# Three-layer mean-aggregation graph network over normalised features of 100000 nodes

A Trainium2 kernel in raw Bass, and a series of changes to it. Each change is traced through the code, then its result is given.

The kernel normalises the node features into `h0_dram` and then runs three graph layers, each walking 392 pairs of 128-node tiles through `pipeline`, with peeled steps around a hardware loop and four buffer slots. Per pair, the gpsimd engine gathers neighbour rows into `nbr`, the scalar and vector engines split them into `nbr_hi` and `nbr_lo` where a layer uses the split, and the tensor engine sums them with one-hot `select` matrices. Layer 0 carries ones in `nbr` columns `D:D_ONES`, so column `D` of the sums counts edges; layers 0 and 1 then transpose and apply dense products in split precision. The engines run separate instruction streams that only explicit semaphores order, and many buffers are parts of one `layer_mem` tensor. A run-time flag selects a `general` pass that sums edges one step at a time when it is set.

## The inputs

The reference program's inputs, by name, type and shape:

~~~text
x: float32 [100000, 128]
src: int32 [150000]
dst: int32 [150000]
L0_gnn_ws0: float32 [128, 256]
L0_gnn_wn0: float32 [128, 256]
L0_gnn_b0: float32 [256]
L0_gnn_ws1: float32 [256, 256]
L0_gnn_wn1: float32 [256, 256]
L0_gnn_b1: float32 [256]
L0_gnn_ws2: float32 [256, 128]
L0_gnn_wn2: float32 [256, 128]
L0_gnn_b2: float32 [128]
~~~

## The kernel

This version passes the check below. Parts that the changes do not touch are left out, as marked.

~~~python
import concourse.bass as bass
from concourse import mybir
from contextlib import ExitStack
FP32 = mybir.dt.float32
FP32R = mybir.dt.float32r
BF16 = mybir.dt.bfloat16
I32 = mybir.dt.int32
ALU = mybir.AluOpType
ACT = mybir.ActivationFunctionType
AX = mybir.AxisListType
P = 128
N_NODES = 100000
N_EDGES = 150000
D = 128
H = 256
PAIR = 2 * P
SLOTS = 4
PAIRS = -(-N_NODES // (PAIR * SLOTS)) * SLOTS
TILES = 2 * PAIRS
N_PAD = TILES * P
GROUP = 4 * P
GROUPS = N_PAD // GROUP
CHUNKS = 7
TP = TILES // CHUNKS
ROW = 120
ROWS = N_EDGES // ROW
WROWS = 3
WIN = WROWS * ROW
EP = 125
EW = N_EDGES // EP
SENTINEL = 1 << 20
EPS = 1e-5
NORM_SLOTS = 7
NORM_BEFORE_KEYS = 3
NORM_AFTER_KEYS = NORM_BEFORE_KEYS + P // 8
D_ONES = D + 2
L1_SPLIT = 1
LAYER_MEM = 5 * CHUNKS * WIN
class Step:
    def __init__(self, use, slot, total, looped, slots):
        self.use, self.slot, self.total, self.looped, self.slots = use, slot, total, looped, slots
        self.n = use * slots + slot if not looped or slot else use * slots
        self.half = slot % 2
    def back(self, lag):
        at = self.slot - lag
        rounds = at // self.slots
        return Step(self.use + rounds if rounds else self.use, at % self.slots, self.total, self.looped, self.slots)
    def live(self):
        return self.looped or 0 <= self.n < self.total
    def has(self, earlier):
        return self.looped or self.n >= earlier
def peeled(step, first, last, total, slots=SLOTS):
    for n in range(first, last):
        step(Step(n // slots, n % slots, total, False, slots))
def looped(eng, step, first_use, last_use, total, slots=SLOTS):
    with eng.Fori(first_use, last_use) as i:
        for slot in range(slots):
            step(Step(i, slot, total, True, slots))
def pipeline(eng, step, total, lag, rounds=2, slots=SLOTS):
    assert lag < rounds * slots and total % slots == 0
    peeled(step, 0, rounds * slots, total, slots)
    looped(eng, step, rounds, total // slots, total, slots)
    peeled(step, total, total + lag, total, slots)
def build(nc, x, src, dst, ws0, wn0, b0, ws1, wn1, b1, ws2, wn2, b2, out):
    h0_dram = nc.dram_tensor("h0_rows", [N_PAD, D], FP32).ap()
    p_dram = nc.dram_tensor("p_rows", [N_PAD, H], FP32).ap()
    q_dram = nc.dram_tensor("q_rows", [N_PAD, H], FP32).ap()
    z_dram = nc.dram_tensor("z_rows", [N_PAD, D], FP32).ap()
    h0_sums = nc.dram_tensor("h0_sums", [N_PAD, D], FP32).ap()
    p_sums = nc.dram_tensor("p_sums", [N_PAD, H], FP32).ap()
    z_sums = nc.dram_tensor("z_sums", [N_PAD, D], FP32).ap()
    y_dram = nc.dram_tensor("y_rows", [N_PAD, D], FP32).ap()
    samples_dram = nc.dram_tensor("dst_samples", [EP, EW // ROW], FP32).ap()
    degree_dram = nc.dram_tensor("general_degrees", [N_PAD, 1], FP32).ap()
# ... lines 75 to 78 left out
    with ExitStack() as ctx:
        def sb(name, shape, dt=FP32):
            return ctx.enter_context(nc.sbuf_tensor(name, shape, dt))
        def sem(name):
            return ctx.enter_context(nc.semaphore(name))
        def sems(name, n=SLOTS):
            return [sem(f"{name}{i}") for i in range(n)]
# ... lines 86 to 109 left out
        taken = [0]
        def part(a, b):
            at = taken[0]
            taken[0] += a * b
            assert taken[0] <= LAYER_MEM
            return layer_mem[:, at:at + a * b].rearrange("p (a b) -> p a b", a=a)
# ... lines 116 to 152 left out
        own = [t[:, :].rearrange("p (j f) -> p j f", j=2) for t in loaded_rows]
        nbr = [part(2, H) for i in range(SLOTS)]
        nbr_hi = [sb(f"nbr_hi{i}", [P, 2, H], FP32R) for i in range(2)]
        nbr_lo = [sb(f"nbr_lo{i}", [P, 2, H], FP32R) for i in range(2)]
        gather_at = [sb(f"gather_at{i}", [P, 2], I32) for i in range(SLOTS)]
        select = [sb(f"select{i}", [P, 2, P], FP32R) for i in range(2)]
        degree = [sb(f"degree{i}", [P, 2]) for i in range(2)]
        own_scaled = [part(2, D) for i in range(2)]
        agg = [part(2, H) for i in range(2)]
        cat_hi = [sb(f"cat_hi{i}", [P, 2, PAIR], FP32R) for i in range(2)]
        cat_lo = [sb(f"cat_lo{i}", [P, 2, PAIR], FP32R) for i in range(2)]
        h1 = [part(2, PAIR) for i in range(2)]
        hid_hi = [sb(f"hid_hi{i}", [P, 2, PAIR], FP32R) for i in range(2)]
        hid_lo = [sb(f"hid_lo{i}", [P, 2, PAIR], FP32R) for i in range(2)]
        p_out = [t[:, :].rearrange("p (j f) -> p j f", j=2) for t in stored_rows]
        q_out = [part(2, H) for i in range(SLOTS)]
        z_out = [part(2, D) for i in range(SLOTS)]
        y_out = [part(2, D) for i in range(SLOTS)]
        x_in = [part(2, D) for i in range(SLOTS)]
        y_plus_sums = [part(2, D) for i in range(2)]
        src_all = win_src_mem[0:EP, 0:EW]
        ge_base = keys_t
        ge_taken = [0]
        def ge_part(rows, width):
            at = ge_taken[0]
            ge_taken[0] += width
            assert ge_taken[0] <= CHUNKS * WIN
            return wf_key_mem[0:rows, at:at + width]
        zero_rows = ge_part(P, 4 * H)
        ge_dst_b = ge_part(EP, EP)
        ge_same = ge_part(EP, EP)
        ge_before = ge_part(EP, EP)
# ... lines 185 to 196 left out
        ps = {k: [ctx.enter_context(nc.psum_tensor(f"ps_{k}{i}", [P, 512], FP32)) for i in range(2)]
# ... lines 198 to 206 left out
        faults_ready, faults_summed, flag_set = sem("faults_ready"), sem("faults_summed"), sem("flag_set")
        tables_ready = sem("tables_ready")
        nbr_cleared = sem("nbr_cleared")
        x_loaded, stats_done, moments_ready = sems("x_loaded", NORM_SLOTS), sem("stats_done"), sem("moments_ready")
        std_ready, recip_done, norm_ready = sem("std_ready"), sem("recip_done"), sem("norm_ready")
        h0_ready, h0_stored = sem("h0_ready"), sems("h0_stored", NORM_SLOTS)
        class Layer:
            def __init__(self, n):
                self.own_loaded = sems(f"own_loaded_{n}_")
                self.index_copied = sem(f"index_copied_{n}")
                self.gathered = sems(f"gathered_{n}_")
                self.selected = sem(f"selected_{n}")
                self.summed = sem(f"summed_{n}")
                self.rows_ready = sem(f"rows_ready_{n}")
                self.stored = sems(f"stored_{n}_")
                if n < 2:
                    self.nbr_hi_ready = sem(f"nbr_hi_ready_{n}")
                    self.nbr_split = sem(f"nbr_split_{n}")
                    self.agg_ready = sem(f"agg_ready_{n}")
                    self.turned = sem(f"turned_{n}")
                    self.hi_ready = sem(f"turned_hi_ready_{n}")
                    self.lo_ready = sem(f"turned_lo_ready_{n}")
                    self.dense_done = sem(f"dense_done_{n}")
                if n == 0:
                    self.own_scaled = sem("own_scaled_done")
# ... lines 232 to 241 left out
                if n == 2:
                    self.x_loaded = sems("x_in_loaded")
                    self.y_added = sem("y_added")
        sp_may_load = sem("sp_may_load")
        pool_may_go = sem("pool_may_go")
        L0, L1, L2 = Layer(0), Layer(1), Layer(2)
        ge_loaded, ge_zeroed = sem("ge_loaded"), sem("ge_zeroed")
        ge_dve, ge_spread, ge_turned, ge_index = sem("ge_dve"), sem("ge_spread"), sem("ge_turned"), sem("ge_index")
# ... lines 250 to 253 left out
        ge_nodes_set = sem("ge_nodes_set")
        def pair_rows(table, s):
            return table[bass.ds(s.n * PAIR, PAIR), :].rearrange("(j p) f -> p j f", p=P)
        def group_rows(table, s):
            return table[bass.ds(s.n * GROUP, GROUP), :].rearrange("(p j) f -> p j f", p=P)
        def sum_bank(layer, s):
            return (ps["agg"] + ps["hid"])[s.half if layer is L0 else s.slot][:, :]
        def out_bank(j):
            return ps["out"][j][:, :]
        def all_stored(eng, stored, per_slot):
            for one in stored:
                eng.wait_ge(one, per_slot * 16)
        SLOT_USES = PAIRS // SLOTS
        GENERAL = [(h0_dram, h0_sums, D), (p_dram, p_sums, H), (z_dram, z_sums, D)]
        ZERO_ROWS = 4 * P
        block = ctx.enter_context(nc.Block())
        @block.sync
        def _(sp):
# ... lines 272 to 289 left out
            for part in range(3):
                sp.dma_start(bias3[part:part + 1, :], bias_part[:, part, :]).then_inc(bias_moved, 16)
            def load_x(s):
                if not s.live():
# ... lines 294 to 299 left out
            def general(pass_no):
                table, sums, width = GENERAL[pass_no]
                with sp.If(sp.value_load(general_flag[0:1, 0:1], min_val=0, max_val=1) != 0):
                    if pass_no == 0:
                        sp.dma_start(src_all[:, :], src_flat).then_inc(ge_loaded, 16)
                        sp.wait_ge(ge_zero_made, 1)
                        sp.dma_start(degree_dram.rearrange("(a p c) o -> a p (c o)", a=1, p=P)[0],
                                     zero_rows[:, 0:TILES]).then_inc(ge_zeroed, 16)
                        sp.wait_ge(ge_zeroed, 16)
                    done = [1, 1 + GROUPS, 1 + 2 * GROUPS][pass_no]
                    with sp.Fori(0, GROUPS) as i:
                        sp.dma_start(sums[bass.ds(i * ZERO_ROWS, ZERO_ROWS), :]
                                     .rearrange("(p j) f -> p (j f)", p=P),
                                     zero_rows[:, 0:4 * width]).then_inc(ge_zeroed, 16)
                        sp.wait_ge(ge_zeroed, i * 16 + (done + 1) * 16)
                        sp.sem_inc(sp_may_load, 1)
                    sp.sem_inc(ge_cleared, 1)
                    if pass_no == 0:
                        sp.wait_ge(ge_put[0], 16 * 2 * EW)
                        sp.dma_start(ge_base[:, :], degree_dram.rearrange("(t p) o -> p (t o)", p=P),
                                     allow_slow_non_contiguous=True
                                     ).then_inc(ge_base_loaded, 16)
            def load_own(layer, table, width, s, freed):
                if not s.live():
                    return
                if s.has(SLOTS):
                    sp.wait_ge(freed, s.back(SLOTS).n + 1)
                    sp.sem_inc(sp_may_load, 1)
                sp.dma_start(own[s.slot][:, :, 0:width], pair_rows(table, s)).then_inc(layer.own_loaded[s.slot], 16)
            sp.wait_ge(flag_set, 1)
            all_stored(sp, h0_stored, GROUPS // NORM_SLOTS)
            general(0)
            pipeline(sp, lambda s: load_own(L0, h0_dram, D, s, L0.turned), PAIRS, 0)
            all_stored(sp, L0.stored, 2 * SLOT_USES)
            general(1)
            pipeline(sp, lambda s: load_own(L1, q_dram, H, s, L1.agg_ready), PAIRS, 0)
            all_stored(sp, L1.stored, 2 * SLOT_USES)
            general(2)
            def layer2_loads(s):
                if s.live() and s.has(SLOTS):
                    sp.wait_ge(L2.rows_ready, s.back(SLOTS).n + 1)
                    sp.sem_inc(sp_may_load, 1)
                sp.dma_start(own[s.slot][:, :, 0:D], pair_rows(y_dram, s)).then_inc(L2.own_loaded[s.slot], 16)
                sp.dma_start(x_in[s.slot][:, :, :], pair_rows(x, s)).then_inc(L2.x_loaded[s.slot], 16)
            pipeline(sp, layer2_loads, PAIRS, 0)
            all_stored(sp, L2.stored, SLOT_USES)
        @block.gpsimd
        def _(pool):
# ... lines 348 to 364 left out
            def general(pass_no):
                table, sums, width = GENERAL[pass_no]
                with pool.If(pool.value_load(general_flag[0:1, 0:1], min_val=0, max_val=1) != 0):
                    if pass_no == 0:
                        pool.memset(zero_rows[:, :], 0.0).then_inc(ge_zero_made, 1)
                        pool.iota(slot_index[:, :], pattern=[[P, TILES]], base=0, channel_multiplier=1
                                  ).then_inc(ge_index_set, 1)
                    pool.wait_ge(ge_cleared, pass_no + 1)
                    with_degree = pass_no == 0
                    puts = 2 if with_degree else 1
                    with pool.Fori(0, EW) as i:
                        pool.wait_ge(ge_index, i + (pass_no * EW + 1))
                        pool.sem_inc(pool_may_go, 1)
                        pool.indirect_dma_start(ge_msg[:, 0:width], None, table,
                                                bass.IndirectOffsetOnAxis(ge_src[:, :], axis=0),
                                                bounds_check=last_row, oob_is_err=False).then_inc(ge_fetched[pass_no], 16)
                        pool.indirect_dma_start(ge_cur[:, 0:width], None, sums,
                                                bass.IndirectOffsetOnAxis(ge_at[:, :], axis=0),
                                                bounds_check=last_row, oob_is_err=False).then_inc(ge_fetched[pass_no], 16)
                        if with_degree:
                            pool.indirect_dma_start(ge_deg[:, :], None, degree_dram,
                                                    bass.IndirectOffsetOnAxis(ge_at[:, :], axis=0),
                                                    bounds_check=N_PAD - 1, oob_is_err=False
                                                    ).then_inc(ge_fetched[pass_no], 16)
                        pool.wait_ge(ge_new_ready, i + (pass_no * EW + 1))
                        pool.sem_inc(pool_may_go, 1)
                        pool.indirect_dma_start(sums, bass.IndirectOffsetOnAxis(ge_put_at[:, :], axis=0),
                                                ge_new[:, 0:width], None,
                                                bounds_check=last_row, oob_is_err=False).then_inc(ge_put[pass_no], 16)
                        if with_degree:
                            pool.indirect_dma_start(degree_dram, bass.IndirectOffsetOnAxis(ge_put_at[:, :], axis=0),
                                                    ge_deg_new[:, :], None,
                                                    bounds_check=N_PAD - 1, oob_is_err=False).then_inc(ge_put[pass_no], 16)
                        pool.wait_ge(ge_put[pass_no], i * (16 * puts) + 16 * puts)
                        pool.sem_inc(pool_may_go, 1)
                    if pass_no == 0:
                        pool.wait_ge(ge_index_set, 1)
            def gathers(layer, table, width):
                def gather(s):
# ... lines 404 to 409 left out
                    for j in range(2):
                        pool.indirect_dma_start(nbr[s.slot][:, j, 0:width], None, table,
                                                bass.IndirectOffsetOnAxis(gather_at[s.slot][:, j:j + 1], axis=0),
                                                bounds_check=last_row, oob_is_err=False
                                                ).then_inc(layer.gathered[s.slot], 16)
                def step(s):
# ... lines 416 to 419 left out
                    if t.live():
                        pool.wait_ge(L0.h1_hi_ready, t.n + 1)
                        if t.has(2):
                            pool.wait_ge(L0.dense_done, t.back(2).n + 1)
                        pool.sem_inc(pool_may_go, 1)
                        pool.tensor_tensor(hid_lo[t.half][:, :, :], h1[t.half][:, :, :],
                                           hid_hi[t.half][:, :, :].bitcast(FP32), ALU.subtract
                                           ).then_inc(L0.h1_lo_ready, 1)
                if layer is L0:
                    pipeline(pool, step, PAIRS, 8, rounds=3)
                else:
                    pipeline(pool, step, PAIRS, 0)
            def gather_pass(layer, pass_no):
                table, sums, width = GENERAL[pass_no]
                with pool.If(pool.value_load(general_flag[0:1, 0:1], min_val=0, max_val=1) != 0):
                    gathers(layer, sums, width)
                with pool.Else():
                    gathers(layer, table, width)
            pool.wait_ge(flag_set, 1)
            pool.wait_ge(tables_ready, 1)
            for q in range(SLOTS):
                pool.memset(nbr[q][:, :, :], 0.0).then_inc(nbr_cleared, 1)
            pool.wait_ge(nbr_cleared, SLOTS)
            for q in range(SLOTS):
                pool.memset(nbr[q][:, :, D:D_ONES], 1.0).then_inc(nbr_cleared, 1)
            all_stored(pool, h0_stored, GROUPS // NORM_SLOTS)
            general(0)
            gather_pass(L0, 0)
            all_stored(pool, L0.stored, 2 * SLOT_USES)
            general(1)
            gather_pass(L1, 1)
            all_stored(pool, L1.stored, 2 * SLOT_USES)
            general(2)
            gather_pass(L2, 2)
        @block.scalar
        def _(act):
            act.wait_ge(const_made, 1)
            act.wait_ge(w_loaded, 16 * 9)
            act.activation(w_hi[:, :, :], weights[:, :, :], ACT.Copy).then_inc(w_hi_ready, 1)
            def norm_step(s):
# ... lines 460 to 471 left out
                if u.live():
                    act.wait_ge(h0_ready, u.n + 1)
                    act.dma_start(group_rows(h0_dram, u), norm_rows[u.slot][:, :, :]).then_inc(h0_stored[u.slot], 16)
            pipeline(act, norm_step, GROUPS, 2, slots=NORM_SLOTS)
            def nbr_hi_part(layer, s, tiles, width):
                if not s.live():
                    return
                act.wait_ge(layer.gathered[s.slot], (s.use + 1) * 32)
                if s.has(2):
                    act.wait_ge(layer.summed, s.back(2).n + 1)
                act.activation(nbr_hi[s.half][:, 0:tiles, 0:width], nbr[s.slot][:, 0:tiles, 0:width], ACT.Copy
                               ).then_inc(layer.nbr_hi_ready, 1)
            def layer0(first):
                nbr_hi_part(L0, first, 2, D_ONES)
                s = first.back(2)
                if s.live():
                    act.wait_ge(L0.own_loaded[s.slot], (s.use + 1) * 16)
                    act.wait_ge(L0.scale_ready, s.n + 1)
                    if s.has(2):
                        act.wait_ge(L0.agg_ready, s.back(2).n + 1)
                    for j in range(2):
                        last = act.activation(own_scaled[s.half][:, j, :], own[s.slot][:, j, 0:D], ACT.Copy,
                                              scale=self_scale[:, bass.ds(s.n * 2 + j, 1)])
                    last.then_inc(L0.own_scaled, 1)
                t = first.back(6)
                if t.live():
                    act.wait_ge(L0.dense_done, t.n + 1)
                    if t.has(SLOTS):
                        act.wait_ge(L0.stored[t.slot], t.use * 32)
                    for j in range(2):
                        last = act.activation(p_out[t.slot][:, j, :], out_bank(j)[:, 0:H], ACT.Copy)
                    last.then_inc(L0.p_ready, 1)
                t = first.back(3)
                if t.live():
                    act.wait_ge(L0.turned, t.n + 1)
                    if t.has(2):
                        act.wait_ge(L0.hid_done, t.back(2).n + 1)
                    act.activation(cat_hi[t.half][:, :, :], ps["turn"][t.half][:, :].rearrange("p (k n) -> p k n", k=2),
                                   ACT.Copy).then_inc(L0.hi_ready, 1)
                u = first.back(8)
                if u.live():
                    act.wait_ge(L0.rows_ready, u.n + 1)
                    act.dma_start(pair_rows(p_dram, u), p_out[u.slot][:, :, :]).then_inc(L0.stored[u.slot], 16)
                    act.dma_start(pair_rows(q_dram, u), q_out[u.slot][:, :, :]).then_inc(L0.stored[u.slot], 16)
                t = first.back(4)
                if t.live():
                    act.wait_ge(L0.hid_done, t.n + 1)
                    if t.has(2):
                        act.wait_ge(L0.h1_lo_ready, t.back(2).n + 1)
                    for m in range(2):
                        last = act.activation(h1[t.half][:, m, :], ps["hid"][t.half][:, m * PAIR:(m + 1) * PAIR],
                                              ACT.Relu, bias=b0_col[:, m:m + 1])
                    last.then_inc(L0.h1_made, 1)
            act.wait_ge(nbr_cleared, 2 * SLOTS)
            pipeline(act, layer0, PAIRS, 8, rounds=3)
            def layer1(first):
                nbr_hi_part(L1, first, L1_SPLIT, H)
                t = first.back(4)
                if t.live():
                    act.wait_ge(L1.dense_done, t.n + 1)
                    if t.has(SLOTS):
                        act.wait_ge(L1.stored[t.slot], t.use * 32)
                    act.activation(z_out[t.slot][:, :, :],
                                   ps["out"][t.half][:, :].rearrange("p (j f) -> p j f", j=2)[:, :, 0:D],
                                   ACT.Copy).then_inc(L1.z_ready, 1)
                u = first.back(6)
                if u.live():
                    act.wait_ge(L1.rows_ready, u.n + 1)
                    act.dma_start(pair_rows(z_dram, u), z_out[u.slot][:, :, :]).then_inc(L1.stored[u.slot], 16)
                    act.dma_start(pair_rows(y_dram, u), y_out[u.slot][:, :, :]).then_inc(L1.stored[u.slot], 16)
                t = first.back(2)
                if t.live():
                    act.wait_ge(L1.turned, t.n + 1)
                    if t.has(2):
                        act.wait_ge(L1.dense_done, t.back(2).n + 1)
                    act.activation(hid_hi[t.half][:, :, :], ps["turn"][t.half][:, :].rearrange("p (k n) -> p k n", k=2),
                                   ACT.Relu).then_inc(L1.hi_ready, 1)
            pipeline(act, layer1, PAIRS, 6, rounds=3)
            def layer2(s):
                u = s.back(1)
                if u.live():
                    act.wait_ge(L2.rows_ready, u.n + 1)
                    act.dma_start(pair_rows(out, u), y_out[u.slot][:, :, :]).then_inc(L2.stored[u.slot], 16)
            pipeline(act, layer2, PAIRS, 1)
        @block.vector
        def _(dve):
# ... lines 558 to 736 left out
            def copies_index(layer, s):
                if not s.live():
                    return
                if s.has(SLOTS):
                    dve.wait_ge(layer.gathered[s.slot], s.use * 32)
                dve.tensor_copy(gather_at[s.slot][:, :], slot_index[:, bass.ds(s.n * 2, 2)]
                                ).then_inc(layer.index_copied, 1)
            def selects(layer, s):
                if not s.live():
                    return
                if s.has(2):
                    dve.wait_ge(layer.summed, s.back(2).n + 1)
                for j in range(2):
                    last = dve.tensor_scalar(select[s.half][:, j, :], iota_row[:, :],
                                             slot_node[:, bass.ds(s.n * 2 + j, 1)], None, op0=ALU.is_equal)
                last.then_inc(layer.selected, 1)
            def nbr_lo_part(layer, s, tiles, width):
                if not s.live():
                    return
                dve.wait_ge(layer.nbr_hi_ready, s.n + 1)
                if s.has(2):
                    dve.wait_ge(layer.summed, s.back(2).n + 1)
                dve.tensor_tensor(nbr_lo[s.half][:, 0:tiles, 0:width], nbr[s.slot][:, 0:tiles, 0:width],
                                  nbr_hi[s.half][:, 0:tiles, 0:width].bitcast(FP32), ALU.subtract
                                  ).then_inc(layer.nbr_split, 1)
            def means(layer, s, width, added):
                dve.wait_ge(layer.summed, s.n + 1)
                if s.has(2):
                    dve.wait_ge(layer.turned, s.back(2).n + 1)
                for j in range(2):
                    last = dve.scalar_tensor_tensor(agg[s.half][:, j, 0:width],
                                                    sum_bank(layer, s)[:, j * H:j * H + width],
                                                    inv_degree[:, bass.ds(s.n * 2 + j, 1)],
                                                    added[:, j, 0:width], op0=ALU.mult, op1=ALU.add)
                last.then_inc(layer.agg_ready, 1)
            general(0)
            def layer0(first):
                copies_index(L0, first)
                selects(L0, first.back(4))
                nbr_lo_part(L0, first.back(4), 2, D_ONES)
                s = first.back(5)
                if s.live():
                    dve.wait_ge(L0.summed, s.n + 1)
                    two = bass.ds(s.n * 2, 2)
                    counts = sum_bank(L0, s).rearrange("p (j f) -> p j f", j=2)[:, :, D]
                    dve.scalar_tensor_tensor(degree[s.half][:, :], counts, fast[:, :], base_degree[:, two],
                                             op0=ALU.mult, op1=ALU.add).then_inc(L0.degree_done, 1)
                t = s.back(4)
                if t.live():
                    dve.wait_ge(L0.h1_made, t.n + 1)
                    if t.has(2):
                        dve.wait_ge(L0.dense_done, t.back(2).n + 1)
                    dve.tensor_copy(hid_hi[t.half][:, :, :], h1[t.half][:, :, :]).then_inc(L0.h1_hi_ready, 1)
                if s.live():
                    dve.wait_ge(L0.degree_done, s.n + 1)
                    dve.reciprocal(inv_degree[:, two], degree[s.half][:, :]).then_inc(L0.recip_done, 1)
                t = s.back(6)
                if t.live():
                    dve.wait_ge(L0.p_ready, t.n + 1)
                    if t.has(SLOTS):
                        dve.wait_ge(L0.stored[t.slot], t.use * 32)
                    for j in range(2):
                        last = dve.scalar_tensor_tensor(q_out[t.slot][:, j, :], p_out[t.slot][:, j, :],
                                                        self_scale[:, bass.ds(t.n * 2 + j, 1)],
                                                        out_bank(j)[:, H:2 * H], op0=ALU.mult, op1=ALU.add)
                    last.then_inc(L0.rows_ready, 1)
                if s.live():
                    dve.wait_ge(L0.recip_done, s.n + 1)
                    dve.tensor_scalar(self_scale[:, two], inv_degree[:, two], fast[:, :], None, op0=ALU.mult
                                      ).then_inc(L0.scale_ready, 1)
                t = s.back(1)
                if t.live():
                    dve.wait_ge(L0.own_scaled, t.n + 1)
                    means(L0, t, D, own_scaled[t.half])
                t = s.back(2)
                if t.live():
                    dve.wait_ge(L0.hi_ready, t.n + 1)
                    if t.has(2):
                        dve.wait_ge(L0.hid_done, t.back(2).n + 1)
                    dve.tensor_tensor(cat_lo[t.half][:, :, :], ps["turn"][t.half][:, :].rearrange("p (k n) -> p k n", k=2),
                                      cat_hi[t.half][:, :, :].bitcast(FP32), ALU.subtract).then_inc(L0.lo_ready, 1)
            dve.wait_ge(nbr_cleared, 2 * SLOTS)
            pipeline(dve, layer0, PAIRS, 11, rounds=4)
            general(1)
            def layer1(first):
                copies_index(L1, first)
                selects(L1, first.back(4))
                nbr_lo_part(L1, first.back(4), L1_SPLIT, H)
                s = first.back(5)
                t = s.back(2)
                if t.live():
                    dve.wait_ge(L1.hi_ready, t.n + 1)
                    if t.has(2):
                        dve.wait_ge(L1.dense_done, t.back(2).n + 1)
                    dve.scalar_tensor_tensor(hid_lo[t.half][:, :, :],
                                             ps["turn"][t.half][:, :].rearrange("p (k n) -> p k n", k=2), 0.0,
                                             hid_hi[t.half][:, :, :].bitcast(FP32), op0=ALU.max, op1=ALU.subtract
                                             ).then_inc(L1.lo_ready, 1)
                t = s.back(4)
                if t.live():
                    dve.wait_ge(L1.z_ready, t.n + 1)
                    if t.has(SLOTS):
                        dve.wait_ge(L1.stored[t.slot], t.use * 32)
                    for j in range(2):
                        last = dve.scalar_tensor_tensor(y_out[t.slot][:, j, :], z_out[t.slot][:, j, :],
                                                        self_scale[:, bass.ds(t.n * 2 + j, 1)],
                                                        ps["out"][t.half][:, j * H + D:(j + 1) * H],
                                                        op0=ALU.mult, op1=ALU.add)
                    last.then_inc(L1.rows_ready, 1)
                if s.live():
                    dve.wait_ge(L1.own_loaded[s.slot], (s.use + 1) * 16)
                    means(L1, s, H, own[s.slot])
            pipeline(dve, layer1, PAIRS, 9, rounds=4)
            general(2)
            def layer2(first):
                copies_index(L2, first)
                selects(L2, first.back(4))
                s = first.back(5)
                if s.live():
                    dve.wait_ge(L2.own_loaded[s.slot], (s.use + 1) * 16)
                    dve.wait_ge(L2.summed, s.n + 1)
                    if s.has(2):
                        dve.wait_ge(L2.rows_ready, s.back(2).n + 1)
                    for j in range(2):
                        last = dve.scalar_tensor_tensor(y_plus_sums[s.half][:, j, :],
                                                        sum_bank(L2, s)[:, j * H:j * H + D],
                                                        inv_degree[:, bass.ds(s.n * 2 + j, 1)],
                                                        own[s.slot][:, j, 0:D], op0=ALU.mult, op1=ALU.add)
                    last.then_inc(L2.y_added, 1)
                t = s.back(1)
                if t.live():
                    dve.wait_ge(L2.y_added, t.n + 1)
                    dve.wait_ge(L2.x_loaded[t.slot], (t.use + 1) * 16)
                    if t.has(SLOTS):
                        dve.wait_ge(L2.stored[t.slot], t.use * 16)
                    dve.tensor_tensor(y_out[t.slot][:, :, :], y_plus_sums[t.half][:, :, :], x_in[t.slot][:, :, :],
                                      ALU.add).then_inc(L2.rows_ready, 1)
            pipeline(dve, layer2, PAIRS, 6, rounds=3)
        @block.tensor
        def _(pe):
# ... lines 877 to 886 left out
            def general(pass_no):
                table, sums, width = GENERAL[pass_no]
                with pe.If(pe.value_load(general_flag[0:1, 0:1], min_val=0, max_val=1) != 0):
                    with_degree = pass_no == 0
                    fetches = 3 if with_degree else 2
                    first = pass_no * EW
                    with pe.Fori(0, EW) as i:
                        pe.wait_ge(ge_spread, i + (first + 1))
                        nc.tensor.matmul(ps["hid"][1][0:EP, 0:EP], ge_dst_b[:, :], ident[0:EP, 0:EP],
                                         is_transpose=True, start=True, stop=True).then_inc(ge_turned, 1)
                        pe.wait_ge(ge_index, i + (first + 1))
                        pe.wait_ge(ge_fetched[pass_no], i * (16 * fetches) + 16 * fetches)
                        nc.tensor.matmul(ps["hid"][0][0:EP, 0:width], ge_same[:, :], ge_msg[:, 0:width],
                                         start=True, stop=True).then_inc(ge_summed, 1)
                    pe.wait_ge(ge_new_ready, first + EW)
            def sums(layer, s, width, split):
                if not s.live():
                    return
                if split:
                    pe.wait_ge(layer.nbr_split, s.n + 1)
                if split < 2:
                    pe.wait_ge(layer.gathered[s.slot], (s.use + 1) * 32)
                pe.wait_ge(layer.selected, s.n + 1)
                banks = 2 if layer is L0 else SLOTS
                if s.has(banks):
                    pe.wait_ge(layer.y_added if layer is L2 else layer.agg_ready, s.back(banks).n + 1)
                for j in range(2):
                    o = sum_bank(layer, s)[:, j * H:j * H + width]
                    if j < split:
                        nc.tensor.matmul(o, select[s.half][:, j, :], nbr_hi[s.half][:, j, 0:width],
                                         start=True, stop=False)
                        last = nc.tensor.matmul(o, select[s.half][:, j, :], nbr_lo[s.half][:, j, 0:width],
                                                start=False, stop=True)
                    else:
                        last = nc.tensor.matmul(o, select[s.half][:, j, :].bitcast(FP32), nbr[s.slot][:, j, 0:width],
                                                start=True, stop=True)
                last.then_inc(layer.summed, 1)
            pe.wait_ge(w_ready, 1)
            pe.wait_ge(bias_moved, 16 * 3)
            pe.wait_ge(flag_set, 1)
            pe.wait_ge(nbr_cleared, 2 * SLOTS)
            general(0)
            def product(o, pairs, first=True, last=True):
                terms = [t for (a_hi, a_lo), (b_hi, b_lo) in pairs
                         for t in ((a_hi, b_hi), (a_hi, b_lo), (a_lo, b_hi))]
                for n, (a, b) in enumerate(terms):
                    ins = nc.tensor.matmul(o, a, b, start=first and n == 0, stop=last and n == len(terms) - 1)
                return ins
            def layer0(s):
                sums(L0, s, D_ONES, 2)
                t = s.back(5)
                if t.live():
                    pe.wait_ge(L0.h1_lo_ready, t.n + 1)
                    if t.has(1):
                        pe.wait_ge(L0.p_ready, t.back(1).n + 1)
                        pe.wait_ge(L0.rows_ready, t.back(1).n + 1)
                    for j in range(2):
                        nodes = slice(j * P, (j + 1) * P)
                        product(out_bank(j), [
                            ((hid_hi[t.half][:, m, nodes], hid_lo[t.half][:, m, nodes]),
                             tuple(w[:, W1 + 2 * m:W1 + 2 * m + 2, :].rearrange("p t n -> p (t n)") for w in (w_hi, w_lo)))
                            for m in range(2)], last=False)
                        last = nc.tensor.matmul(out_bank(j)[:, H:2 * H], ones3[:, :], bias3[:, 0:H],
                                                start=False, stop=True)
                    last.then_inc(L0.dense_done, 1)
                t = s.back(2)
                if t.live():
                    pe.wait_ge(L0.agg_ready, t.n + 1)
                    pe.wait_ge(L0.own_loaded[t.slot], (t.use + 1) * 16)
                    if t.has(2):
                        pe.wait_ge(L0.lo_ready, t.back(2).n + 1)
                    for j in range(2):
                        for k, rows in enumerate((own[t.slot], agg[t.half])):
                            at = k * PAIR + j * P
                            last = nc.tensor.matmul(ps["turn"][t.half][:, at:at + P], rows[:, j, 0:D], ident[:, :],
                                                    is_transpose=True, start=True, stop=True)
                    last.then_inc(L0.turned, 1)
                t = s.back(3)
                if t.live():
                    pe.wait_ge(L0.lo_ready, t.n + 1)
                    if t.has(2):
                        pe.wait_ge(L0.h1_made, t.back(2).n + 1)
                    for m in range(2):
                        out_features = slice(m * P, (m + 1) * P)
                        last = product(ps["hid"][t.half][:, m * PAIR:(m + 1) * PAIR],
                                       [((w_hi[:, W0 + k, out_features], w_lo[:, W0 + k, out_features]),
                                         (cat_hi[t.half][:, k, :], cat_lo[t.half][:, k, :])) for k in range(2)])
                    last.then_inc(L0.hid_done, 1)
            pipeline(pe, layer0, PAIRS, 5)
            general(1)
            def layer1(s):
                sums(L1, s, H, L1_SPLIT)
                t = s.back(3)
                if t.live():
                    pe.wait_ge(L1.lo_ready, t.n + 1)
                    if t.has(2):
                        pe.wait_ge(L1.z_ready, t.back(2).n + 1)
                        pe.wait_ge(L1.rows_ready, t.back(2).n + 1)
                    for j in range(2):
                        o = ps["out"][t.half][:, j * H:(j + 1) * H]
                        nodes = slice(j * P, (j + 1) * P)
                        product(o, [((hid_hi[t.half][:, m, nodes], hid_lo[t.half][:, m, nodes]),
                                     (w_hi[:, W2 + m, :], w_lo[:, W2 + m, :])) for m in range(2)], last=False)
                        last = nc.tensor.matmul(o[:, D:2 * D], ones3[:, :], bias3[:, H:H + D], start=False, stop=True)
                    last.then_inc(L1.dense_done, 1)
                t = s.back(1)
                if t.live():
                    pe.wait_ge(L1.agg_ready, t.n + 1)
                    if t.has(2):
                        pe.wait_ge(L1.lo_ready, t.back(2).n + 1)
                    for m in range(2):
                        for j in range(2):
                            at = m * PAIR + j * P
                            last = nc.tensor.matmul(ps["turn"][t.half][:, at:at + P], agg[t.half][:, j, m * P:(m + 1) * P],
                                                    ident[:, :], is_transpose=True, start=True, stop=True)
                    last.then_inc(L1.turned, 1)
# ... lines 1003 to 1005 left out
INPUTS = ["x", "src", "dst", "L0_gnn_ws0", "L0_gnn_wn0", "L0_gnn_b0", "L0_gnn_ws1", "L0_gnn_wn1", "L0_gnn_b1",
          "L0_gnn_ws2", "L0_gnn_wn2", "L0_gnn_b2"]
def kernel(**inputs):
# ... lines 1009 to 1013 left out
    for name in INPUTS:
# ... lines 1015 to 1020 left out
        args.append(nc.dram_tensor(f"in_{name}", a.shape, mybir.dt.from_np(a.dtype), kind="ExternalInput").ap())
    out = nc.dram_tensor("out_rows", (N_PAD, D), FP32, kind="ExternalOutput").ap()
# ... lines 1023 to 1026 left out
~~~

## The check

Each version is built for the chip and then run in the instruction-level simulator with its race detector on. The run must end, and the outputs must be finite and agree with the reference within bounds. A version can fail by a data race (a PSUM bank conflict among them), a semaphore race, a deadlock, NaN or inf, wrong values, a read of memory that it has not written, or a refusal by the build. The simulator fills memory that was never written with NaN and refuses most reads of bytes that still belong to an earlier tile.

## Change 1, to the kernel above

~~~diff
--- before.py
+++ after.py
@@ -169,6 +169,7 @@
         z_out = [part(2, D) for i in range(SLOTS)]
         y_out = [part(2, D) for i in range(SLOTS)]
         x_in = [part(2, D) for i in range(SLOTS)]
+        distance = [part(2, P) for i in range(2)]
         y_plus_sums = [part(2, D) for i in range(2)]
         src_all = win_src_mem[0:EP, 0:EW]
         ge_base = keys_t
@@ -216,6 +217,8 @@
                 self.index_copied = sem(f"index_copied_{n}")
                 self.gathered = sems(f"gathered_{n}_")
                 self.selected = sem(f"selected_{n}")
+                if n == 1:
+                    self.distance_made = sem("distance_made")
                 self.summed = sem(f"summed_{n}")
                 self.rows_ready = sem(f"rows_ready_{n}")
                 self.stored = sems(f"stored_{n}_")
@@ -332,7 +335,15 @@
             pipeline(sp, lambda s: load_own(L0, h0_dram, D, s, L0.turned), PAIRS, 0)
             all_stored(sp, L0.stored, 2 * SLOT_USES)
             general(1)
-            pipeline(sp, lambda s: load_own(L1, q_dram, H, s, L1.agg_ready), PAIRS, 0)
+            def layer1_transfers(s):
+                load_own(L1, q_dram, H, s, L1.agg_ready)
+                t = s.back(8)
+                if t.live():
+                    sp.wait_ge(L1.rows_ready, t.n + 1)
+                    sp.sem_inc(sp_may_load, 1)
+                    sp.dma_start(pair_rows(z_dram, t), z_out[t.slot][:, :, :]).then_inc(L1.stored[t.slot], 16)
+                    sp.dma_start(pair_rows(y_dram, t), y_out[t.slot][:, :, :]).then_inc(L1.stored[t.slot], 16)
+            pipeline(sp, layer1_transfers, PAIRS, 8, rounds=3)
             all_stored(sp, L1.stored, 2 * SLOT_USES)
             general(2)
             def layer2_loads(s):
~~~

The change adds a `distance` buffer pair and a `distance_made` semaphore, and makes the sync engine issue stores of `z_out` and `y_out` in layer 1, where `layer1` on the scalar engine also issues them. Two things are to be checked: whether `layer_mem` has room for the added `distance` parts, and whether each count awaited on `L1.stored` still means that every store it stands for has landed.

`LAYER_MEM` is 5 * 7 * 360 = 12600 columns. The printed parts from `nbr` (2048) to `y_plus_sums` (512) add up to 10240, and two `part(2, P)` add 512, giving 10752. The `assert` in `part` guards the total, and the added parts fit.

On the scalar engine `layer1` issues two stores per pair, each adding 16 to `L1.stored[u.slot]`. `layer1_transfers` issues the same two on the sync engine, so one slot use yields 64. The waits still ask for `t.use * 32`, and `all_stored` asks for 3136 of 6272. Half of the stores satisfy them while the others may still read `z_out`. This fault needs a reused slot, so pair 4.

Pair 0 already breaks. When `L1.rows_ready` reaches 1, `sp.wait_ge(L1.rows_ready, t.n + 1)` and `act.wait_ge(L1.rows_ready, u.n + 1)` both pass, and both engines write the same 256 rows of `z_dram`. Neither waits for the other's increment of `L1.stored[0]`. The Trainium skill's page "DMA: Bandwidth & Descriptors" gives the completion semaphore as the ordering a kernel author has between DMAs, so the two writes of `z_rows` race.

Verdict: it fails with a data race.

Result: the version failed with a data race.

~~~text
RaceCondition: Single-core race (core 0)
WRITE(z_rows) without proper synchronization with prior op WRITE(z_rows) that updates stored_1_0 to 16, but this WRITE only waited on stored_1_0 >= 0. Both are SDMA packets (numbered per (queue, engine) ring, over the whole run, in the order their producers registered them): prior is packets on HWDGE queue of SP (qSPDynamicHW) engines 0,1,2,3,4,5,6,7,8,9,10,11,12,13,14,15 (#613 on engine 0); current is packets on HWDGE queue of Activation (qActDynamicHW) engines 0,1,2,3,4,5,6,7,8,9,10,11,12,13,14,15 (#980 on engine 0): different DMA queues, and nothing but a waited semaphore orders packets acr [cut]
[cut]
~~~

## Change 2, to the kernel above

~~~diff
--- before.py
+++ after.py
@@ -522,7 +522,6 @@
                         last = act.activation(h1[t.half][:, m, :], ps["hid"][t.half][:, m * PAIR:(m + 1) * PAIR],
                                               ACT.Relu, bias=b0_col[:, m:m + 1])
                     last.then_inc(L0.h1_made, 1)
-            act.wait_ge(nbr_cleared, 2 * SLOTS)
             pipeline(act, layer0, PAIRS, 8, rounds=3)
             def layer1(first):
                 nbr_hi_part(L1, first, L1_SPLIT, H)
~~~

The change removes the scalar engine's wait on `nbr_cleared` before its layer 0 pipeline. Two things are to be checked: whether the memset of `nbr` columns `D:D_ONES` is ordered before the first `nbr_hi_part` reads through `L0.gathered` or another semaphore, and whether for later pairs the wait on `L0.summed` carries the tensor engine's own wait on `nbr_cleared`.

`nbr_hi_part` reads `nbr[s.slot]` columns 0:130 after `act.wait_ge(layer.gathered[s.slot], (s.use + 1) * 32)`. Columns 128:130 come from the second memset round, since layer 0 gathers write only `0:width`, that is 0:128. On the gpsimd engine `pool.wait_ge(nbr_cleared, SLOTS)` covers the first four memsets alone.

Each gather takes its offsets from `gather_at[s.slot]`, which the vector engine writes in `copies_index`. The kernel above is free of races, so that copy is ordered before the gather. The copy itself stands behind `dve.wait_ge(nbr_cleared, 2 * SLOTS)`, and eight increments mean both rounds of four memsets are complete. The chain runs memset, vector wait, copy, gather, `L0.gathered[s.slot]`, activation. The ones are ordered before every read, pairs 0 and 1 included.

From pair 2 on, `act.wait_ge(layer.summed, s.back(2).n + 1)` applies as well. The tensor engine raises `L0.summed` in `sums`, after its own `pe.wait_ge(nbr_cleared, 2 * SLOTS)`. That carries the same eight increments a second way.

Verdict: it passes the check.

Result: the version passed the check.

## Change 3, to the kernel above

~~~diff
--- before.py
+++ after.py
@@ -820,7 +820,6 @@
             general(1)
             def layer1(first):
                 copies_index(L1, first)
-                selects(L1, first.back(4))
                 nbr_lo_part(L1, first.back(4), L1_SPLIT, H)
                 s = first.back(5)
                 t = s.back(2)
@@ -933,7 +932,7 @@
                     ins = nc.tensor.matmul(o, a, b, start=first and n == 0, stop=last and n == len(terms) - 1)
                 return ins
             def layer0(s):
-                sums(L0, s, D_ONES, 2)
+                sums(L0, s, H, 2)
                 t = s.back(5)
                 if t.live():
                     pe.wait_ge(L0.h1_lo_ready, t.n + 1)
~~~

The change drops the `selects` call from the vector engine's `layer1` and widens the layer 0 `sums` call on the tensor engine from `D_ONES` to `H` columns. Two things are to be checked: whether all columns of `nbr_hi` and `nbr_lo` that the layer 0 matmuls read have been written, and whether every wait on `L1.selected` in `sums` has an increment that satisfies it.

`nbr_hi_part(L0, first, 2, D_ONES)` and `nbr_lo_part(L0, first.back(4), 2, D_ONES)` write columns 0:130 of both tiles. With width `H`, `sums` reads `nbr_hi[s.half][:, j, 0:width]`, that is columns 0:256. The calls of width `H` belong to layer 1, behind the layer 0 pipelines on both engines. For pair 0 the first matmul therefore reads columns 130:256 of `nbr_hi0` before anything has been written there, and the simulator refuses the read. On a chip this read alone would do no harm: each sum column depends on its own operand column, and layer 0 uses columns 0:128 in `means` and column `D` in `counts`.

`pe.wait_ge(layer.selected, s.n + 1)` asks for 1 at pair 0 of layer 1. The removed `selects(L1, first.back(4))` held the increment, so `L1.selected` stays 0 and the tensor engine would stop there, with `L1.summed` stuck at 0 and the vector engine waiting in `means`. That second fault would hang a chip too, but `layer1` follows the whole layer 0 pipeline, so the unwritten `nbr_hi` columns are met first.

Verdict: it reads memory that it has not written, or goes out of bounds.

Result: the version read memory that it had not written, or went out of bounds.

~~~text
RuntimeError: Attempt to read data for sbuf tensor nbr_hi0 (id: 95) accessed memory that's partially uninitialized
~~~

## Change 4, to the kernel above

~~~diff
--- before.py
+++ after.py
@@ -815,7 +815,6 @@
                         dve.wait_ge(L0.hid_done, t.back(2).n + 1)
                     dve.tensor_tensor(cat_lo[t.half][:, :, :], ps["turn"][t.half][:, :].rearrange("p (k n) -> p k n", k=2),
                                       cat_hi[t.half][:, :, :].bitcast(FP32), ALU.subtract).then_inc(L0.lo_ready, 1)
-            dve.wait_ge(nbr_cleared, 2 * SLOTS)
             pipeline(dve, layer0, PAIRS, 11, rounds=4)
             general(1)
             def layer1(first):
~~~

The change removes the vector engine's wait on `nbr_cleared` before its layer 0 pipeline. Two things are to be checked: whether `L0.nbr_hi_ready` orders both memset rounds of `nbr` before the subtraction in `nbr_lo_part`, and whether the vector instructions of `layer0` that run ahead of that wait touch no bytes that those memsets write.

`nbr_lo_part` starts with `dve.wait_ge(layer.nbr_hi_ready, s.n + 1)`. The scalar engine raises `L0.nbr_hi_ready` on the completion of its Copy into `nbr_hi`, and its layer 0 pipeline stands behind `act.wait_ge(nbr_cleared, 2 * SLOTS)`. Eight increments are the four memsets to 0.0 and the four to 1.0. Memsets, scalar wait, Copy, increment and subtraction therefore form one chain, and both rounds precede the vector read.

Before pair 0's subtraction at step 4, the vector engine issues `copies_index` for pairs 0 to 4 and `selects` for pair 0. They write `gather_at` and `select`, which are separate `sb` tensors, while `nbr` is cut from `layer_mem`. Their inputs `slot_index`, `iota_row` and `slot_node` are read again in layer 2, after layer 1 gathers have overwritten columns 0:256 of `nbr`, so they share no bytes with it.

An early copy may also release a gather before the second memset round ends. That gather writes columns 0:128, the round writes 128:130, and the first round is complete by `pool.wait_ge(nbr_cleared, SLOTS)`. No bytes meet.

Verdict: it passes the check.

Result: the version passed the check.

## Change 5, on top of change 2

~~~diff
--- before.py
+++ after.py
@@ -814,7 +814,6 @@
                         dve.wait_ge(L0.hid_done, t.back(2).n + 1)
                     dve.tensor_tensor(cat_lo[t.half][:, :, :], ps["turn"][t.half][:, :].rearrange("p (k n) -> p k n", k=2),
                                       cat_hi[t.half][:, :, :].bitcast(FP32), ALU.subtract).then_inc(L0.lo_ready, 1)
-            dve.wait_ge(nbr_cleared, 2 * SLOTS)
             pipeline(dve, layer0, PAIRS, 11, rounds=4)
             general(1)
             def layer1(first):
@@ -854,8 +853,6 @@
                 if s.live():
                     dve.wait_ge(L2.own_loaded[s.slot], (s.use + 1) * 16)
                     dve.wait_ge(L2.summed, s.n + 1)
-                    if s.has(2):
-                        dve.wait_ge(L2.rows_ready, s.back(2).n + 1)
                     for j in range(2):
                         last = dve.scalar_tensor_tensor(y_plus_sums[s.half][:, j, :],
                                                         sum_bank(L2, s)[:, j * H:j * H + D],
~~~

The change removes the vector engine's wait on `nbr_cleared` before layer 0 and its layer 2 wait on `L2.rows_ready` before it writes `y_plus_sums`. Two things are to be checked: whether the add that reads a half of `y_plus_sums` is ordered before that half is overwritten two pairs later, and whether the ones in `nbr` columns `D:D_ONES` are ordered before the scalar and vector engines read them.

`y_plus_sums[s.half]` is written and read by the vector engine alone: written for pair s, read by the add one step later, written again one step after that. The Trainium skill's page "PSUM — Partial Sum Buffer" calls the VectorE queue strict FIFO, so the add is issued ahead of the overwrite, with `copies_index` and `selects` between them, but with the wait on `L2.rows_ready` gone no wait shows the add complete before the overwrite. This lies in layer 2, behind all of layer 0.

The version it starts from has no scalar wait on `nbr_cleared`. For pair 0, `nbr_hi_part` waits only for `L0.gathered[0]` at 32, because `s.has(2)` is false, so the tensor engine's wait does not reach it through `L0.summed`. The gathers follow `pool.wait_ge(nbr_cleared, SLOTS)`, whose four increments are the memsets to 0.0. The vector wait for eight ahead of `copies_index`, which reached the gathers through `gather_at`, is gone too.

The gathers write columns 0:128 and follow a wait for the memsets to 0.0 alone, so `L0.gathered[0]` does not show the memsets to 1.0 of columns 128:130 complete. The scalar Copy reads 0:130 of `nbr[0]` while `pool.memset(nbr[q][:, :, D:D_ONES], 1.0)` for slot 0 may be unfinished: a race on `layer_mem`.

Verdict: it fails with a data race.

Result: the version failed with a data race.

~~~text
RaceCondition: Single-core race (core 0)
READ(layer_mem) without proper synchronization with prior op WRITE(layer_mem) which is Pool instruction #57, but this READ is only synchronized with Pool instructions through #56.
Prior Instruction I-707 :  PL Memset wait:S[nbr_cleared]>=4 out=[dt.float32@layer_mem_set+128:[[12600, 128], [256, 2], [1, 2]]] mode=Const constant=1065353216  update:S[nbr_cleared]++1
Current Instruction I-1866 : ACT Activation wait:S[gathered_0_0]>=32 out=[dt.float32r@nbr_hi0_set:[[512, 128], [256, 2], [1, 130]]] in=[dt.float32@layer_mem_set:[[12600, 128], [256, 2], [1, 130]], 0, 1, 0] func=ActivationFunctionType.Copy  update:S[nbr_hi_ready_0]++1
~~~

## Change 6, to the kernel above

~~~diff
--- before.py
+++ after.py
@@ -773,7 +773,7 @@
             def layer0(first):
                 copies_index(L0, first)
                 selects(L0, first.back(4))
-                nbr_lo_part(L0, first.back(4), 2, D_ONES)
+                nbr_lo_part(L0, first.back(4), 2, D + 1)
                 s = first.back(5)
                 if s.live():
                     dve.wait_ge(L0.summed, s.n + 1)
~~~

The change narrows the layer 0 `nbr_lo_part` call on the vector engine from `D_ONES` to `D + 1` columns. Two things are to be checked: whether column `D` of `sum_bank`, which `counts` reads, still receives the full edge count, and whether every `nbr_lo` column that the layer 0 `sums` matmuls read at width `D_ONES` has been written beforehand.

`counts` takes `[:, :, D]` of the sum bank, column 128. `nbr_hi_part(L0, first, 2, D_ONES)` still copies columns 0:130, and the narrowed subtraction writes `nbr_lo` columns 0:129, column 128 included. Both operands of the count column exist: the ones in `nbr_hi` and their remainder in `nbr_lo`. The edge count is unchanged.

`sums(L0, s, D_ONES, 2)` has `split` 2, so for both tiles the second matmul reads `nbr_lo[s.half][:, j, 0:width]` with width 130. The vector engine writes 129 of those columns per tile. `pe.wait_ge(layer.nbr_split, s.n + 1)` orders the matmul after the subtraction, but column 129 is not part of that subtraction. The wider `nbr_lo_part(L1, first.back(4), L1_SPLIT, H)` runs only after the vector engine's whole layer 0 pipeline.

So pair 0 reads column 129 of `nbr_lo0` with nothing written there, and the simulator refuses the read. Only the simulator's rule is broken: sum column 129 depends on operand column 129 alone, and `means` with width `D` and `counts` leave it unused.

Verdict: it reads memory that it has not written, or goes out of bounds.

Result: the version read memory that it had not written, or went out of bounds.

~~~text
RuntimeError: Attempt to read data for sbuf tensor nbr_lo0 (id: 97) accessed memory that's partially uninitialized
~~~

## Change 7, to the kernel above

~~~diff
--- before.py
+++ after.py
@@ -441,7 +441,7 @@
                 pool.memset(nbr[q][:, :, :], 0.0).then_inc(nbr_cleared, 1)
             pool.wait_ge(nbr_cleared, SLOTS)
             for q in range(SLOTS):
-                pool.memset(nbr[q][:, :, D:D_ONES], 1.0).then_inc(nbr_cleared, 1)
+                pool.memset(nbr[q][:, :, D:D + 1], 1.0).then_inc(nbr_cleared, 1)
             all_stored(pool, h0_stored, GROUPS // NORM_SLOTS)
             general(0)
             gather_pass(L0, 0)
@@ -482,7 +482,7 @@
                 act.activation(nbr_hi[s.half][:, 0:tiles, 0:width], nbr[s.slot][:, 0:tiles, 0:width], ACT.Copy
                                ).then_inc(layer.nbr_hi_ready, 1)
             def layer0(first):
-                nbr_hi_part(L0, first, 2, D_ONES)
+                nbr_hi_part(L0, first, 2, H)
                 s = first.back(2)
                 if s.live():
                     act.wait_ge(L0.own_loaded[s.slot], (s.use + 1) * 16)
~~~

The change sets only column `D` of each `nbr` slot to one, and widens the scalar engine's layer 0 `nbr_hi_part` call from `D_ONES` to `H` columns. Two things are to be checked: whether the layer 0 results depend on no value in column `D + 1` of the sums, and whether `nbr` columns `D_ONES:H` are written and ordered before the wider activation reads them.

`pool.memset(nbr[q][:, :, :], 0.0)` writes all 256 columns of both tiles, and `pool.wait_ge(nbr_cleared, SLOTS)` completes that round before the ones are set. Column 128 then becomes 1.0 and column 129 keeps 0.0. Layer 0 gathers write columns 0:128 and leave it so. `nbr_hi` holds 0 there, `nbr_lo` holds 0 - 0, and sum column 129 is 0. `counts` reads `[:, :, D]`, column 128, and `means` with width `D` reads 0:128, so the results do not depend on column 129.

The wider activation reads `nbr` columns 130:256, written by that first round. Both rounds still contain four memsets, each adding 1, so `act.wait_ge(nbr_cleared, 2 * SLOTS)` still awaits all eight before the scalar engine's layer 0 pipeline starts.

Its output `nbr_hi` is `[P, 2, H]`, so 256 columns fit. Readers in layer 0 stay at 130 columns, and from pair 2 on `act.wait_ge(layer.summed, s.back(2).n + 1)` orders the tensor reads of a half before its next write. Each byte read is written and ordered.

Verdict: it passes the check.

Result: the version passed the check.
